# A change to a kernel

A Trainium2 kernel in raw Bass. Each change is traced through the code before it is run; then its result is given, and at the end why.

## The inputs

From the reference program:

~~~python
kernel_name = 'mk_xattn_ffn_d1_seqx_r4_11aa29'
~~~

The reference program's inputs, by name, type and shape:

~~~text
x: float32 [8, 512, 256]
ctx_2048: float32 [8, 512, 512]
mask_BxS2_fk1: float32 [8, 512]
L0_xattn_W_src: float32 [512, 512]
L0_xattn_b_src: float32 [512]
L0_xattn_W_tgt: float32 [256, 256]
L0_xattn_b_tgt: float32 [256]
L0_xattn_W_out: float32 [256, 512]
L0_xattn_b_out: float32 [256]
L0_ffn_gate_w: float32 [16, 256]
L0_ffn_w_gate: float32 [16, 256, 128]
L0_ffn_w_up: float32 [16, 256, 128]
L0_ffn_w_down: float32 [16, 128, 256]
L0_ffn_sw_gate: float32 [256, 128]
L0_ffn_sw_up: float32 [256, 128]
L0_ffn_sw_down: float32 [128, 256]
~~~

## The kernel

This version passes the check below. Parts that the changes do not touch are left out, as marked.

~~~python
from collections import Counter
from contextlib import ExitStack
import concourse.bass as bass
from concourse import mybir
F32 = mybir.dt.float32
F32R = mybir.dt.float32r
I32 = mybir.dt.int32
ALU = mybir.AluOpType
ACT = mybir.ActivationFunctionType
AX = mybir.AxisListType
B, S, D, F = 8, 512, 256, 512
HEADS, HD = 8, 32
E, H = 16, 128
NG = 2 * B
NU = 8 * NG
LN_EPS = 1e-5
# ... lines 17 to 23 stand in the diff
LAG = 2
NH = LAG + 1
N_LN1, N_LN2, N_GROWS, N_GATE = 24, 28, 18, 14
TODO = [(b, e) for b in range(B) for e in range(E + 1)]
def order():
    def chain(name, count, *key):
        return [(name, *key, i) for i in range(count)]
    out = []
    def run(c, k=None):
        k = len(c) if k is None else min(k, len(c))
        out.extend(c[:k])
        del c[:k]
    def pieces(g):
# ... lines 37 to 45 stand in the diff
        if j == 0:
            return [(0, [("mask_bias", b)]), *own]
        own.append((7.75, [("load_x", b + 2), ("load_mask", b + 2)] if b + 2 < B else []))
        if b + 1 < B:
            own += [((4.75, 5, 5.5, 6, 6.5, 7.5)[k], ahead(b + 1, k)) for k in range(6)]
        return own
    def ahead(b, part):
        if part >= 4:
            return [("turn_x", b, part - 4)]
# ... lines 55 to 60 stand in the diff
    run(ln, 8)
    out.append(("wt_hi",))
    out.extend(("ctx", 0, k) for k in range(4))
    out.append(("ws_hi",))
# ... lines 65 to 75 stand in the diff
    out += [*both_max(0, 0, range(4)), ("y", 0, 0, 0), *both_max(0, 1, range(4)), ("y", 0, 0, 1), ("shift", 0, 0)]
    run(ln)
# ... lines 78 to 90 stand in the diff
        if g + 1 < NG:
            when = [(t, n // 2, n % 2) for n, t in enumerate((0, 0.5, 1, 1.5, 2.5, 3.5, 4.5, 5.5))]
            if g == 0:
                when = [(min(t + 1, 7), h, p) for t, h, p in when]
            for at, h, p in when:
                slots[at] += both_max(g + 1, h, (2 * p, 2 * p + 1))
            slots[2.5 if g else 3.5].append(("shift", g + 1, 0))
            slots[7.5].append(("shift", g + 1, 1))
        if g + 2 < NG:
# ... lines 100 to 109 stand in the diff
            slots[6].append(("early_w", 1))
            for n in range(3, 8):
                slots[n + 0.75] += norm[:7]
                del norm[:7]
        if g == NG - 1:
            slots[0].append(("early_w", 2))
            slots[1].append(("turn_x2", 0, 0))
            slots[2].append(("turn_x2", 0, 1))
            slots[3].append(("early_w", 3))
            slots[4].append(("early_w", 4))
            slots[5.75] += gating[:1]
# ... lines 121 to 143 stand in the diff
    def load_c(upto):
        nonlocal cb
        while cb < min(upto, B * E) and cb // E in turned:
            out.append(("load_c", cb))
# ... lines 148 to 188 left out
COUNT = {}
_seen = Counter()
for _step in ORDER:
# ... lines 192 to 199 stand in the diff
BANK_BEFORE = dict(zip(RING3[3:], RING3)) | dict(zip(RING2[2:], RING2))
class Waiter:
    def __init__(self, engine):
        self.engine, self.passed = engine, {}
    def wait_ge(self, sem, value):
        if self.passed.get(sem.name, 0) < value:
            self.passed[sem.name] = value
            self.engine.wait_ge(sem, value)
def hi3(ah, al, bh, bl):
    return [(ah, bh), (ah, bl), (al, bh)]
def f32(ap):
    return ap.bitcast(F32)
def build(nc, x, ctxT, mask, WsT, bs_k, bs_v, WtT, bt, WoT, bo, gate, wg, wu, wd, ident, out):
    cscr = nc.dram_tensor("combine_scratch", (B, E, S), F32, kind="Internal").ap()
    with ExitStack() as top:
        made = {}
        def sem(name):
            if name not in made:
                made[name] = top.enter_context(nc.semaphore(name))
            return made[name]
        P = [top.enter_context(nc.psum_tensor(f"ps{i}", [128, 512], F32)) for i in range(4)]
        STP = [top.enter_context(nc.psum_tensor(f"pst{i}", [128, 2, 512], F32)) for i in range(2)]
        GP = [P[0][:, :], P[1][:, :], STP[1][:, 0, :], STP[1][:, 1, :]]
        YP = STP[0]
        at_first_end = ORDER.index(("first_ends",))
        early_steps = set(ORDER[:at_first_end])
        def bank(step):
            return P[BANK[step] + (0 if step in early_steps else 2)][:, :]
# ... lines 228 to 230 left out
        ID = sb("ident_sb", [128, 128])
        X1 = sb("x1", [128, 4 * B, D])
# ... lines 233 to 236 left out
        s1 = maker(p1)
        early_at = -(-nc.sbuf_base // 32) * 32
        CR = s1("ctx_raw", [128, 4, S])
        CH, CL = s1("ctx_h", [128, 4, S], F32R), s1("ctx_l", [128, 4, S], F32R)
        WSh, WSl = s1("wsrc_h", [128, 4, 512], F32R), s1("wsrc_l", [128, 4, 512], F32R)
        WTh, WTl = s1("wtgt_h", [128, 2, D], F32R), s1("wtgt_l", [128, 2, D], F32R)
        FB = s1("f_buf", [128, 2, S])
        PH = {n: s1(f"{n}_h", [128, S], F32R) for n in "qk"}
        PL = {n: s1(f"{n}_l", [128, S], F32R) for n in "qk"}
# ... lines 246 to 273 stand in the diff
            size = 4
            for n in shape[1:]:
# ... lines 276 to 290 left out
        HHB, HLB = s2("hh", [128, NH, S], F32R), s2("hl", [128, NH, S], F32R)
# ... lines 292 to 294 left out
        DNh, DNl = (WX[:, :, 1024 + D * n:1024 + D * n + D] for n in range(2))
        def count(*step):
            return COUNT[step]
        def bank_free(step):
            s = BANK_BEFORE.get(step)
# ... lines 300 to 307 stand in the diff
                return sem("y_add"), COUNT[s]
            if kind == "max":
                return sem("max"), COUNT[s]
            if kind == "shift":
# ... lines 312 to 321 stand in the diff
                return sem("x2_lo"), COUNT[s]
            if kind == "gating":
                return sem("gating"), N_GATE * s[1] + 1
            if kind == "turn_c":
                return sem("ct"), COUNT[s]
            return sem("o_add"), COUNT[s]
        def stacked(g, h):
# ... lines 329 to 334 stand in the diff
            return sem(f"ld_mask{b % 2}"), 16 * (b // 2 + 1)
        def row_loaded(g):
            return sem(f"bias_row{g % 2}"), 16 * (g // 2 + 1)
# ... lines 338 to 345 left out
        SMALL = 16 * 5
# ... lines 347 to 352 left out
        def load_mask(e, b):
# ... lines 354 to 357 left out
        def rows(ap, n):
            return ap.rearrange("(a n) -> a n", a=1).to_broadcast([128, n])
        def sync_program(engine):
            sp = Waiter(engine)
# ... lines 362 to 367 left out
            for step in ORDER:
                kind = step[0]
                if kind == "first_loads":
                    load_x(engine, 0)
                    engine.dma_start(ID[:, :], ident).then_inc(sem("ld_ident"), 16)
                    engine.dma_start(ws_raw[0], WsT[0:256, :].rearrange("(k p) o -> p k o", p=128)).then_inc(
                        sem("ld_ws0"), 16)
# ... lines 375 to 381 stand in the diff
                    load_mask(engine, 1)
                    engine.dma_start(wo_raw, WoT.rearrange("(k p) o -> p k o", p=128)).then_inc(sem("ld_wo"), 16)
                elif kind == "load_x":
                    if step[1] == 2:
                        sp.wait_ge(sem("ln1"), LN1)
# ... lines 387 to 393 stand in the diff
                    sp.wait_ge(sem("ctx_lo"), 4 * b)
                    load_ctx(engine, b)
                elif kind == "bias_row":
                    g = step[1]
                    sp.wait_ge(sem("ones"), 3)
                    sp.wait_ge(sem("mask_bias"), g // 2 + 1)
# ... lines 400 to 403 left out
                elif kind == "stack":
                    _, g, h = step
                    z, r = g % 2, slice(32 * h, 32 * h + 32)
                    n = sem(f"stack{z}{h}")
                    sp.wait_ge(sem("q_lo"), g + 1)
                    sp.wait_ge(sem("k_lo"), g + 1)
# ... lines 410 to 415 left out
                elif kind == "shift":
                    _, g, a = step
                    sp.wait_ge(sem("nm"), COUNT[step])
# ... lines 419 to 423 left out
                    sp.wait_ge(sem("q_lo"), NG)
                    sp.wait_ge(sem("k_lo"), NG)
                    sp.wait_ge(sem("v_f"), 2 * B)
                    sp.wait_ge(sem("k"), NG)
                    sp.wait_ge(sem("y_add"), COUNT["y", B - 1, 0, 1])
                    sp.wait_ge(sem("x_bo"), B)
                    sp.wait_ge(sem("mask_bias"), B)
# ... lines 431 to 442 left out
                    sp.wait_ge(sem("ct"), b + 1)
# ... lines 444 to 460 left out
        def tensor_program(engine):
# ... lines 462 to 467 left out
            def turns(parts, done):
                for n, (dst, src) in enumerate(parts):
                    k = src.shape[0]
                    ins = engine.transpose(dst, src, ID[0:k, 0:k])
                ins.then_inc(done, 1)
            def own_bank(step):
                free = bank_free(step)
                if free is not None:
                    pe.wait_ge(*free)
                return bank(step)
            pe.wait_ge(sem("ld_ident"), 16)
            for step in ORDER:
# ... lines 480 to 482 left out
                    pe.wait_ge(sem("ln1"), LN1 * (b + 1))
# ... lines 484 to 490 left out
                    pe.wait_ge(sem("wt_lo"), 1)
# ... lines 492 to 499 left out
                    pe.wait_ge(sem("ws_lo"), 2)
# ... lines 501 to 506 left out
                    pe.wait_ge(sem("ws_lo"), 2)
# ... lines 508 to 520 left out
                        pe.wait_ge(sem("ut_lo"), 2 * (b + 1))
# ... lines 522 to 529 left out
                elif kind == "max":
                    _, g, h, q = step
# ... lines 532 to 534 left out
                    ps = own_bank(step)
                    engine.matmul(ps, QS[0:97, z, h, 128 * q:128 * q + 128], KS[0:97, z, h, :], start=True,
                                  stop=True).then_inc(sem("s_max"), 1)
                elif kind == "shift":
                    _, g, a = step
                    pe.wait_ge(sem("max"), COUNT["max", g, 2 * a + 1, 3])
                    ps = own_bank(step)
                    turns([(ps[0:2, 128 * q:128 * q + 128], MX[:, g % 2, q, 2 * a:2 * a + 2]) for q in range(4)],
                          sem("mx_t"))
                elif kind == "scores":
# ... lines 545 to 551 left out
                    if n >= 2:
                        pe.wait_ge(sem("exp"), n - 1)
                    for i in range(2):
                        ins = engine.matmul(STP[n % 2][:, i, :], KS[0:98, z, 2 * a + i, 128 * k:128 * k + 128],
# ... lines 556 to 583 stand in the diff
                    turns([(gb[:, k, :], GW[:, 128 * k:128 * k + 128]) for k in range(2)], sem("gate_t"))
                elif kind == "turn_x2":
                    _, b, j = step
                    pe.wait_ge(sem("ln2"), LN2 * (b + 1) - 3)
                    ps = own_bank(step)
                    turns([(ps[:, 128 * q:128 * q + 128], XM[:, q, 128 * j:128 * j + 128]) for q in range(4)], sem("x2_t"))
                elif kind == "gating" and step[2] == 0:
# ... lines 591 to 594 left out
                    for q in range(4):
                        tok = slice(128 * q, 128 * q + 128)
                        ins = mms(lp[:, q, :], [y for k in range(2) for y in
                                                hi3(X2h[:, b % 2, k, tok], X2l[:, b % 2, k, tok], GTh[:, k, :], GTl[:, k, :])])
                    ins.then_inc(sem("logit"), 1)
                elif kind == "turn_c":
                    b = step[1]
                    pe.wait_ge(sem("gating"), N_GATE * (b + 1))
# ... lines 603 to 612 stand in the diff
                    b, e = TODO[n]
                    z = b % 2
# ... lines 615 to 622 left out
                elif kind == "down":
# ... lines 624 to 629 left out
                    for j in range(2):
                        o = slice(128 * j, 128 * j + 128)
                        ins = mms(YP[:, j, :], hi3(DNh[:, e, o], DNl[:, e, o], HHB[:, w, :], HLB[:, w, :]),
                                  start=e == 0, stop=e == E)
                    ins.then_inc(sem("dn"), 1)
                elif kind == "store":
                    _, b, half = step
# ... lines 637 to 640 left out
        def scalar_program(engine):
            act = Waiter(engine)
            def copy(dst, src, func=ACT.Copy, **kw):
                return engine.activation(dst, src, func, **kw)
            for step in ORDER:
# ... lines 646 to 652 left out
                elif kind == "ctx":
                    _, b, k = step
# ... lines 655 to 664 left out
                    act.wait_ge(sem("ld_wo"), 16)
                    copy(WOh[:, :, :], wo_raw).then_inc(sem("wo_hi"), 1)
                elif kind == "turn_x":
                    _, b, j = step
                    act.wait_ge(sem("x_t"), 2 * b + j + 1)
                    if b > 0:
                        act.wait_ge(sem("y"), COUNT["y", b - 1, 0, 1])
                        act.wait_ge(sem("q"), 2 * b)
                    copy(XTh[:, j, :], bank(step)).then_inc(sem("xt_hi"), 1)
                elif kind == "cut_q":
                    g = step[1]
                    act.wait_ge(sem("q_f"), g + 1)
# ... lines 677 to 690 stand in the diff
                        prev = [s for s in ORDER if s[0] == "shift"][COUNT[step] - 2]
                        act.wait_ge(*nm_loaded(prev[1], prev[2]))
                    copy(NM[:, :], bank(step)[0:2, :], scale=-1.0).then_inc(sem("nm"), 1)
                elif kind == "scores":
# ... lines 695 to 718 stand in the diff
                        act.wait_ge(*bank_free(step))
                    copy(bank(step)[0:E, 0:D], GW[:, :], ACT.Square, accum_out=GN[:, :]).then_inc(sem("gate_sq"), 1)
                elif step == ("grows", N_GROWS - 1):
                    act.wait_ge(sem("gate_t"), 1)
                    gb = bank(step)[:, 0:2 * E].rearrange("p (k e) -> p k e", k=2)
                    copy(GTh[:, :, :], gb).then_inc(sem("gate_hi"), 1)
                elif kind == "second_starts":
                    act.wait_ge(sem("ctx_lo"), 4 * B)
                    act.wait_ge(sem("q_lo"), NG)
                    act.wait_ge(sem("k_lo"), NG)
                    act.wait_ge(sem("v_f"), 2 * B)
                    act.wait_ge(sem("k"), NG)
                    act.wait_ge(sem("y_add"), COUNT["y", B - 1, 0, 1])
                    act.wait_ge(sem("x_bo"), B)
# ... lines 733 to 740 left out
                elif kind == "turn_x2":
                    _, b, j = step
# ... lines 743 to 746 left out
                elif kind == "gating" and step[2] == 0:
                    b = step[1]
                    act.wait_ge(sem("gating"), N_GATE * b + 1)
                    copy(SC[:, :, :], LG[:, :, :], ACT.Tanh, scale=0.5).then_inc(sem("tanh"), 1)
                elif kind == "turn_c":
                    b = step[1]
                    act.wait_ge(sem("c_t"), b + 1)
                    if b > 0:
# ... lines 755 to 765 stand in the diff
                    if n >= 2:
                        act.wait_ge(sem("hq"), n - 1)
                    copy(SG[:, n % 2, :], GP[2 * n % 4], ACT.Silu).then_inc(sem("silu"), 1)
# ... lines 769 to 783 left out
        def rsqrt(dve, done, at, tag, v, y, i):
            a, b = small[tag, "a"][:, :], small[tag, "b"][:, :]
            dve.wait_ge(done, at)
            if i == 0:
                ins = dve.engine.tensor_scalar(a.bitcast(I32), v.bitcast(I32), 1, None, ALU.arith_shift_right)
            elif i == 1:
                ins = dve.engine.tensor_scalar(y.bitcast(I32), a.bitcast(I32), -1, RSQRT_SEED, ALU.mult, ALU.add)
            elif i % 3 == 2:
                ins = dve.engine.scalar_tensor_tensor(out=a, in0=y, scalar=-0.5, in1=y, op0=ALU.mult, op1=ALU.mult)
            elif i % 3 == 0:
                ins = dve.engine.tensor_tensor(b, a, v, ALU.mult)
# ... lines 795 to 797 left out
        def vector_program(engine):
            dve = Waiter(engine)
            for step in ORDER:
# ... lines 801 to 803 left out
                    at, done = LN1 * b + i, sem("ln1")
# ... lines 805 to 826 left out
                    engine.tensor_tensor(WTl[:, :, :], wt_raw, f32(WTh[:, :, :]), ALU.subtract).then_inc(sem("wt_lo"), 1)
# ... lines 828 to 832 left out
                            sem("ws_lo"), 1)
                elif kind == "mask_bias":
# ... lines 835 to 838 left out
                    engine.tensor_scalar(MR[:, b % 2, :], MB[96:97, b % 2, :], 0.0, MASKED, ALU.is_equal,
                                         ALU.mult).then_inc(sem("mask_bias"), 1)
                elif kind == "turn_x":
                    _, b, j = step
# ... lines 843 to 877 stand in the diff
                    dve.wait_ge(sem("y"), COUNT[step])
                    if part == 0:
                        dve.wait_ge(sem("x_bo"), b + 1)
                    else:
                        dve.wait_ge(sem("y_add"), COUNT["y", b, 0, half])
                    engine.tensor_tensor(xs, bank(step).rearrange("p (n d) -> p n d", n=2), xs, ALU.add).then_inc(
                        sem("y_add"), 1)
                elif kind == "max":
                    _, g, h, q = step
                    dve.wait_ge(sem("s_max"), COUNT[step])
# ... lines 888 to 911 stand in the diff
                        dve.wait_ge(sem("gate_sq"), 1)
                        engine.tensor_scalar(GN[:, :], GN[:, :], 1e-30, None, ALU.max).then_inc(done, 1)
# ... lines 914 to 927 left out
                    dve.wait_ge(sem("q_lo"), NG)
                    dve.wait_ge(sem("x_bo"), B)
# ... lines 930 to 978 left out
                elif kind == "gating":
                    _, b, i = step
                    done, base = sem("gating"), N_GATE * b
# ... lines 982 to 1000 left out
                    elif i == 11:
                        dve.wait_ge(done, base + 11)
                        engine.reciprocal(TS8[:, :, :], TS8[:, :, :]).then_inc(done, 1)
                    elif i == 12:
                        engine.tensor_tensor(SC[:, :, :], SC[:, :, :], REP[:, :, :], ALU.subtract).then_inc(done, 1)
                    elif i == 13:
                        dve.wait_ge(done, base + 13)
# ... lines 1008 to 1016 stand in the diff
                    b, e = TODO[n]
                    w = n % 2
# ... lines 1019 to 1031 left out
                elif kind == "store":
                    _, b, half = step
# ... lines 1034 to 1040 left out
        def gpsimd_program(engine):
            pool = Waiter(engine)
            for step in ORDER:
                kind = step[0]
                if kind == "ones":
                    engine.memset(f32(QS[96:98, :, :, :]), 1.0).then_inc(sem("ones"), 1)
# ... lines 1047 to 1064 stand in the diff
                    engine.tensor_tensor(WOl[:, :, :], wo_raw, f32(WOh[:, :, :]), ALU.subtract).then_inc(sem("wo_lo"), 1)
# ... lines 1066 to 1078 stand in the diff
                    gl = GUl[:, e].rearrange("p a k h -> p (a k) h")
                    pool.wait_ge(sem("w_hi"), 2 * i + 1)
                    engine.tensor_tensor(gl, WR[:, e % NR, 0:4, :], f32(gh), ALU.subtract).then_inc(sem("w_lo"), 1)
                    pool.wait_ge(sem("w_hi"), 2 * i + 2)
                    engine.tensor_tensor(DNl[:, e, :], WR[:, e % NR, 4:6, :].rearrange("p a b -> p (a b)"),
                                         f32(DNh[:, e, :]), ALU.subtract).then_inc(sem("w_lo"), 1)
# ... lines 1085 to 1091 left out
def kernel(x, ctx_2048, mask_BxS2_fk1, L0_xattn_W_src, L0_xattn_b_src, L0_xattn_W_tgt, L0_xattn_b_tgt,
# ... lines 1093 to 1099 left out
    ins = {
        "x": c(a(x).reshape(B * S, D)),
        "ctxT": c(a(ctx_2048).reshape(B * S, F).T),
# ... lines 1103 to 1109 stand in the diff
        "bo": c(a(L0_xattn_b_out)),
        "gate": c(a(L0_ffn_gate_w)),
# ... lines 1112 to 1123 left out
~~~

## The check

Each version is built for the chip and then run in the instruction-level simulator with its race detector on. The run must end, and the outputs must be finite and agree with the reference within bounds. A version can fail by a data race, a semaphore race, a deadlock, NaN or inf, wrong values, a read of memory that it has not written, or a refusal by the build. The simulator fills memory that was never written with NaN and refuses most reads of bytes that still belong to an earlier tile.

## Change 1, to the kernel above

~~~diff
--- before.py
+++ after.py
@@ -17,7 +17,8 @@
 L2_EPS = 1e-12
 MASKED = -1e30
 RSQRT_SEED = 0x5F3759DF
-NB = 4
+NB = 6
+SLOTS = (0, 1, 2, 3, 4, 5, 0, 1, 4, 5, 2, 3, 0, 1, 4, 5)
 NR = 3
 NC = 4
 NEARLY = 5
@@ -37,9 +38,9 @@
         if g >= NG:
             return []
         b, j = divmod(g, 2)
-        own = [(0, [("q", g)]), (0.5, [("cut_q", g)]), (1.25, [("k", g)]),
-               (1.5, [("cut_k", g), ("bias_row", g), ("stack", g, 0), ("stack", g, 1)] if g < 2 else
-                [("cut_k", g), ("stack", g, 0), ("stack", g, 1)]),
+        own = [(0, [("q", g)]), (0.5, [("cut_q", g)]), (1.25, [("k", g), ("cut_k", g)]),
+               (1.5, [("bias_row", g), ("stack", g, 0), ("stack", g, 1)] if g < 2 else
+                [("stack", g, 0), ("stack", g, 1)]),
                (3.5, [("stack", g, 2)]),
                (5.5, [("stack", g, 3)] if g < 2 else [("bias_row", g), ("stack", g, 3)]),
                (3, [("y", b, 0, j)]), (2, [("v", b, j)])]
@@ -55,6 +56,8 @@
         return [("ctx", b, part)] + ([("load_ctx", b + 1)] if part == 3 and b + 1 < B else [])
     def both_max(g, h, qs):
         return [("max", g, h, q) for q in qs]
+    def ln1_of(b):
+        return chain("ln1", N_LN1, b) + [("x_bo", b)]
     out.append(("first_loads",))
     out.append(("ones",))
     ln = chain("ln1", N_LN1, 0)
@@ -65,11 +68,12 @@
     run(ln)
     out += [("load_x", 2), ("load_ctx", 1), ("wt_lo",), ("mask_bias", 0), ("turn_x", 0, 0), ("turn_x", 0, 1),
             ("ws_lo",), ("wo",)]
-    ln = chain("ln1", N_LN1, 1)
+    ln = ln1_of(1)
     run(ln, 6)
     out += [("q", 0), ("cut_q", 0)]
     run(ln, 10)
-    out += [("k", 0), ("cut_k", 0), ("bias_row", 0), *[("stack", 0, h) for h in range(4)]]
+    out += [("k", 0), ("cut_k", 0), ("bias_row", 0), *[("stack", 0, h) for h in range(4)], ("bo",),
+            ("x_bo", 0)]
     for half in range(2):
         out.append(("v", 0, half))
         run(ln, 6)
@@ -78,13 +82,12 @@
     out += [*both_max(0, 2, range(4)), ("q", 1)]
     for n in range(2):
         out.append(("scores", n))
-    out += [("k", 1), ("cut_q", 1), ("cut_k", 1), ("load_mask", 2), ("bias_row", 1), ("stack", 1, 0), ("stack", 1, 1),
+    out += [("k", 1), ("cut_k", 1), ("cut_q", 1), ("load_mask", 2), ("bias_row", 1), ("stack", 1, 0), ("stack", 1, 1),
             *both_max(0, 3, range(4)), ("shift", 0, 1), ("stack", 1, 2), ("stack", 1, 3)]
     for k in range(6):
         out += ahead(1, k)
     grows = chain("grows", N_GROWS)
     norm, gating = chain("ln2", N_LN2, 0), chain("gating", N_GATE, 0)
-    late = []
     for g in range(NG):
         b, j = divmod(g, 2)
         slots = {n / 4: [] for n in range(32)}
@@ -100,10 +103,17 @@
             for at, p in pieces(g + 2):
                 slots[min(at + 2, 7.25) if g == 0 and at < 7.25 else at] += p
         if g > 0:
-            slots[5].append(("turn_u", (g - 1) // 2, (g - 1) % 2))
+            slots[0.5].append(("turn_s", g - 1))
+            slots[1.75] += [("turn_r", g - 1), ("cut_u", g - 1)]
+        slots[0.25].append(("e_add", g, 0, 0))
+        slots[1.25].append(("e_add", g, 0, 1))
+        slots[3.75].append(("e_add", g, 1, 0))
+        slots[5.25].append(("e_add", g, 1, 1))
+        slots[4.75].append(("attend", g, 0))
+        slots[7.25].append(("attend", g, 1))
         if j == 0 and b > 0:
-            slots[6].append(("y", b - 1, 1, 0))
-            slots[7].append(("y", b - 1, 1, 1))
+            slots[5].append(("y", b - 1, 1, 0))
+            slots[6].append(("y", b - 1, 1, 1))
         if g == NG - 2:
             slots[2.25].append(("second_starts",))
             slots[4].append(("early_w", 0))
@@ -121,23 +131,17 @@
             slots[6] += gating[1:6]
             slots[6.75] += gating[6:11]
             slots[7.5] += gating[11:]
-        c = grows if g == 1 else chain("ln1", N_LN1, b + 2) if j == 0 and b + 2 < B else []
+        c = grows if g == 1 else ln1_of(b + 2) if j == 0 and b + 2 < B else []
         for s in range(8):
             n = 8 * g + s
             out.extend(slots[s])
             if n + 2 < NU:
                 out.append(("scores", n + 2))
-            out.extend(slots[s + 0.25] + slots[s + 0.5])
-            out.append(("attend", n))
-            if late:
-                out.append(late.pop(0))
-            if n % 4 == 3:
-                late.append(("finish", n))
-            out.extend(slots[s + 0.75])
+            out.extend(slots[s + 0.25] + slots[s + 0.5] + slots[s + 0.75])
             run(c, 4)
         run(c)
-    out += late
-    out += [("turn_u", B - 1, 1), ("turn_c", 0), ("y", B - 1, 1, 0), ("y", B - 1, 1, 1), ("first_ends",)]
+    out += [("turn_s", NG - 1), ("turn_c", 0), ("turn_r", NG - 1), ("cut_u", NG - 1), ("y", B - 1, 1, 0),
+            ("y", B - 1, 1, 1), ("first_ends",)]
     cb, split = 0, NEARLY
     turned = {0}
     tail = []
@@ -192,8 +196,8 @@
     _seen[_step[0]] += 1
     COUNT[_step] = _seen[_step[0]]
 RING3 = [s for s in ORDER[:ORDER.index(("first_ends",))]
-         if s[0] in ("q", "k", "v", "y", "max", "shift", "turn_x", "turn_u", "finish", "turn_x2", "turn_c")
-         or s in (("gating", 0, 0), ("grows", 0), ("grows", N_GROWS - 1))]
+         if s[0] in ("q", "k", "v", "y", "max", "shift", "turn_x", "turn_s", "turn_r", "turn_x2", "turn_c", "bo")
+         or s[0] == "attend" and s[2] == 1 or s in (("gating", 0, 0), ("grows", 0), ("grows", N_GROWS - 1))]
 RING2 = [s for s in ORDER[ORDER.index(("first_ends",)):]
          if s[0] in ("turn_x2", "turn_c", "store") or (s[0] == "gating" and s[2] == 0)]
 BANK = {s: i % 3 for i, s in enumerate(RING3)} | {s: i % 2 for i, s in enumerate(RING2)}
@@ -246,28 +250,28 @@
         XTh, XTl = s1("xt_h", [128, 2, S], F32R), s1("xt_l", [128, 2, S], F32R)
         XN = s1("xn", [128, 4, D])
         MB = s1("mask_rows", [128, 2, S])
-        BV, BO = s1("bv_rows", [128, D]), s1("bo_rows", [128, D])
+        BVB, BO = s1("bv_cols", [128, 2, 128]), s1("bo_rows", [128, D])
         late_at = nc.sbuf_base
         WOh, WOl = s1("wout_h", [128, 4, D], F32R), s1("wout_l", [128, 4, D], F32R)
         QS, KS = s1("q_stack", [128, 2, 4, S], F32R), s1("k_stack", [128, 2, 4, S], F32R)
-        VB = s1("v_buf", [128, 2, 4, HEADS, 64])
+        VB = s1("v_buf", [128, 2, 4, HEADS, HD])
         EB = s1("e_buf", [128, NB, 2, S])
-        UB = s1("u_buf", [128, 4, D])
-        BK, BT = s1("bk", [128, 2]), s1("bt", [128, 2])
-        OS = s1("o_sb", [128, 2, S])
-        MR = s1("mask_bias_rows", [97, 2, S], F32R)[96:97, :, :]
+        ES = s1("e_sums", [128, 2, 2, S])
+        UB, OS, SS = s1("u_buf", [128, S]), s1("o_sb", [128, S]), s1("sum_sb", [128, S])
+        ON = s1("ones_sb", [128, 128])
+        BK, BT, BV = s1("bk", [128, 2]), s1("bt", [128, 2]), s1("bv", [128, 2])
+        shift_rows = s1("shift_rows", [97, 2, S], F32R)
+        MR, NM = shift_rows[96:97, :, :], shift_rows[0:2, 0, :]
         MX = s1("mx", [128, 2, 4, 4])
-        NM = s1("nm", [2, S], F32R)
         ST1, MV1, RS1 = s1("st1", [128, 4, 6]), s1("mv1", [128, 4, 2]), s1("rs1", [128, 4])
         VE1 = s1("ve1", [128, 4])
-        RU = s1("ru", [128, 4, 2, 1])
+        RU = s1("ru", [128, 4, 4, 1])
         GW = s1("gate_sb", [E, D])
         GN, GR = s1("gate_n", [E, 1]), s1("gate_r", [E, 1])
         UTh, UTl = s1("ut_h", [128, 2, S], F32R), s1("ut_l", [128, 2, S], F32R)
         wt_raw = EB[:, 0, :, :].rearrange("p a b -> p (a b)")[:, 0:512].rearrange("p (k o) -> p k o", k=2)
         wo_raw = EB[:, 1, :, :].rearrange("p a b -> p (a b)").rearrange("p (k o) -> p k o", k=4)
-        ws_raw = [FB[:, :, :].rearrange("p a b -> p (a b)").rearrange("p (k o) -> p k o", k=2),
-                  UB[:, :, :].rearrange("p t d -> p (t d)").rearrange("p (k o) -> p k o", k=2)]
+        ws_raw = [EB[:, n, :, :].rearrange("p a b -> p (a b)").rearrange("p (k o) -> p k o", k=2) for n in (2, 3)]
         place = [early_at]
         def s2(name, shape, dt=F32):
             t = nc.alloc_sbuf_tensor_at(name, shape, dt, offset=place[0])
@@ -300,8 +304,12 @@
             if s is None:
                 return None
             kind = s[0]
-            if kind in ("q", "k"):
-                return sem(f"{kind}_f"), COUNT[s]
+            if kind == "q":
+                return sem("q_f"), COUNT[s]
+            if kind == "k":
+                return sem("k_lo"), COUNT[s]
+            if kind == "bo":
+                return sem("bo"), 1
             if kind == "v":
                 return sem("v_f"), COUNT[s]
             if kind == "y":
@@ -312,10 +320,12 @@
                 return sem("nm"), COUNT[s]
             if kind == "turn_x":
                 return sem("xt_lo"), COUNT[s]
-            if kind == "turn_u":
-                return sem("ut_lo"), COUNT[s]
-            if kind == "finish":
-                return sem("o_norm"), 2 * COUNT[s]
+            if kind == "attend":
+                return sem("s_sb"), s[1] + 1
+            if kind == "turn_s":
+                return sem("recip"), COUNT[s]
+            if kind == "turn_r":
+                return sem("u_norm"), COUNT[s]
             if kind == "grows":
                 return (sem("gate_sq"), 1) if s[1] == 0 else (sem("gate_lo"), 1)
             if kind == "turn_x2":
@@ -329,6 +339,8 @@
             return sem(f"stack{g % 2}{h}"), 96 * (g // 2 + 1)
         def scores_done(g, h):
             return sem("s_t"), COUNT["scores", 8 * g + 4 * (h // 2) + 3]
+        def burst_done(g, part):
+            return sem("av"), 2 * g + part + 1
         def x_loaded(b):
             return sem(f"ld_x{b % 2}"), 16 * (b // 2 + 1)
         def mask_loaded(b):
@@ -375,7 +387,7 @@
                     engine.dma_start(ws_raw[1], WsT[256:512, :].rearrange("(k p) o -> p k o", p=128)).then_inc(
                         sem("ld_ws1"), 16)
                     load_mask(engine, 0)
-                    for dst, src in ((BT, bt), (BK, bs_k), (BV, rows(bs_v, D)), (BO, rows(bo, D)),
+                    for dst, src in ((BT, bt), (BK, bs_k), (BV, bs_v), (BO, rows(bo, D)),
                                      (GW, gate)):
                         engine.dma_start(dst[:, :], src).then_inc(sem("ld_small"), 16)
                     load_x(engine, 1)
@@ -387,7 +399,8 @@
                     load_x(engine, step[1])
                 elif kind == "load_mask":
                     b = step[1]
-                    sp.wait_ge(sem("k_f"), count("k", 2 * b - 3))
+                    sp.wait_ge(sem("q_f"), count("q", 2 * b - 3))
+                    sp.wait_ge(sem("mask_bias"), b - 1)
                     load_mask(engine, b)
                 elif kind == "load_ctx":
                     b = step[1]
@@ -556,28 +569,45 @@
                                             QS[0:98, z, 2 * a + i, :], start=True, stop=True)
                     ins.then_inc(sem("s_t"), 1)
                 elif kind == "attend":
-                    n = step[1]
-                    g, a, k = n // 8, n // 4 % 2, n % 4
-                    b, hh = g // 2, 4 * (g % 2) + 2 * a
+                    _, g, part = step
+                    b, hh = g // 2, 4 * (g % 2)
                     pe.wait_ge(sem("v_f"), 2 * (b + 1))
-                    pe.wait_ge(sem("exp"), n + 1)
-                    if k == 0 and n >= 4:
-                        pe.wait_ge(sem("o_sb"), n // 4)
-                    for i in range(2):
-                        ins = engine.matmul(P[3][64 * i:64 * i + 64, :], VB[:, b % 2, k, hh + i, :],
-                                            EB[:, n % NB, i, :], start=k == 0, stop=k == 3)
+                    if part == 0 and g > 0:
+                        pe.wait_ge(sem("o_sb"), g)
+                    for k in (0, 1) if part == 0 else (2, 3):
+                        pe.wait_ge(sem("exp"), 8 * g + 4 + k + 1)
+                        for i in range(4):
+                            ins = engine.matmul(P[3][32 * i:32 * i + 32, :], VB[:, b % 2, k, hh + i, :],
+                                                EB[:, SLOTS[(8 * g + 4 * (i // 2) + k) % 16], i % 2, :],
+                                                start=k == 0, stop=k == 3)
+                    if part == 1:
+                        ps = own_bank(step)
+                        for i in range(4):
+                            engine.matmul(ps[32 * i:32 * i + 32, :], ON[:, 0:32],
+                                          EB[:, SLOTS[(8 * g + 4 * (i // 2) + 3) % 16], i % 2, :],
+                                          start=True, stop=False)
+                        pe.wait_ge(sem("e_add"), COUNT["e_add", g, 1, 1])
+                        for i in range(4):
+                            ins = engine.matmul(ps[32 * i:32 * i + 32, :], ON[:, 0:32], ES[:, i // 2, i % 2, :],
+                                                start=False, stop=True)
                     ins.then_inc(sem("av"), 1)
-                elif kind == "finish":
-                    i = step[1] // 4
-                    pe.wait_ge(sem("o_sb"), i + 1)
+                elif kind == "turn_s":
+                    g = step[1]
+                    pe.wait_ge(sem("s_sb"), g + 1)
                     ps = own_bank(step)
-                    turns([(ps[:, 128 * q:128 * q + 128], OS[:, i % 2, 128 * q:128 * q + 128]) for q in range(4)],
-                          sem("o_t"))
-                elif kind == "turn_u":
-                    _, b, j = step
-                    pe.wait_ge(sem("o_norm"), 2 * 2 * (2 * b + j + 1))
+                    turns([(ps[:, 128 * q:128 * q + 128], SS[:, 128 * q:128 * q + 128]) for q in range(4)], sem("s_turned"))
+                elif kind == "turn_r":
+                    g = step[1]
+                    pe.wait_ge(sem("spread"), g + 1)
                     ps = own_bank(step)
-                    turns([(ps[:, 128 * q:128 * q + 128], UB[:, q, 128 * j:128 * j + 128]) for q in range(4)], sem("u_t"))
+                    turns([(ps[:, 128 * q:128 * q + 128], SS[:, 128 * q:128 * q + 128]) for q in range(4)], sem("r_turned"))
+                elif kind == "bo":
+                    pe.wait_ge(sem("ld_wo"), 16)
+                    pe.wait_ge(sem("bv_cols"), 2)
+                    ps = own_bank(step)
+                    for k in range(2):
+                        ins = engine.matmul(ps[:, 0:D], BVB[:, k, :], wo_raw[:, 2 + k, :], start=k == 0, stop=k == 1)
+                    ins.then_inc(sem("bo_t"), 1)
                 elif kind == "grows" and step[1] == N_GROWS - 1:
                     pe.wait_ge(sem("gate_n"), N_GROWS - 4)
                     gb = own_bank(step)[:, 0:2 * E].rearrange("p (k e) -> p k e", k=2)
@@ -603,10 +633,10 @@
                     ps = own_bank(step)
                     turns([(ps[0:E, 128 * q:128 * q + 128], LG[:, q, :]) for q in range(4)], sem("c_t"))
                 elif kind == "first_ends":
-                    for s in RING3[-3:]:
-                        pe.wait_ge(*{"y": (sem("y_add"), COUNT["y", B - 1, 1, 1]), "turn_c": (sem("ct"), 1),
-                                     "turn_u": (sem("ut_lo"), 2 * B)}[s[0]])
-                    pe.wait_ge(sem("o_sb"), NU // 4)
+                    pe.wait_ge(sem("y_add"), COUNT["y", B - 1, 1, 1])
+                    pe.wait_ge(sem("ct"), 1)
+                    pe.wait_ge(sem("u_norm"), NG)
+                    pe.wait_ge(sem("o_sb"), NG)
                     pe.wait_ge(sem("exp"), NU)
                 elif kind == "gate_up":
                     n = step[1]
@@ -677,14 +707,22 @@
                     if g > 0:
                         for h in range(4):
                             act.wait_ge(*stacked(g - 1, h))
-                    copy(PH["q"][:, :], FB[:, 0, :]).then_inc(sem("q_hi"), 1)
+                    copy(PH["q"][:, :], FB[:, g % 2, :]).then_inc(sem("q_hi"), 1)
                 elif kind == "cut_k":
                     g = step[1]
-                    act.wait_ge(sem("k_f"), g + 1)
+                    act.wait_ge(sem("k"), g + 1)
+                    act.wait_ge(sem("ld_small"), SMALL)
                     if g > 0:
                         for h in range(4):
                             act.wait_ge(*stacked(g - 1, h))
-                    copy(PH["k"][:, :], FB[:, 1, :]).then_inc(sem("k_hi"), 1)
+                    copy(PH["k"][:, :], bank(("k", g)), ACT.Identity, bias=BK[:, g % 2:g % 2 + 1]).then_inc(sem("k_hi"), 1)
+                elif kind == "v":
+                    _, b, half = step
+                    act.wait_ge(sem("v"), COUNT[step])
+                    if b >= 2:
+                        act.wait_ge(*burst_done(2 * b - 3, 1))
+                    copy(VB[:, b % 2, 2 * half:2 * half + 2, :, :].rearrange("p n h d -> p (n h d)"), bank(step)).then_inc(
+                        sem("v_f"), 1)
                 elif kind == "shift":
                     act.wait_ge(sem("mx_t"), COUNT[step])
                     if COUNT[step] > 1:
@@ -695,24 +733,34 @@
                     n = step[1]
                     act.wait_ge(sem("s_t"), n + 1)
                     if n < NB:
+                        act.wait_ge(sem("wt_lo"), 1)
+                        act.wait_ge(sem("ws_lo"), 2)
                         act.wait_ge(sem("wo_lo"), 1)
+                        act.wait_ge(sem("bo_t"), 1)
                     else:
-                        act.wait_ge(sem("av"), n - NB + 1)
-                    copy(EB[:, n % NB, :, :], STP[n % 2][:, :, :], ACT.Exp, scale=HD ** -0.5).then_inc(sem("exp"), 1)
-                elif kind == "attend":
-                    n = step[1]
-                    if n % 4 == 3:
-                        i = n // 4
-                        act.wait_ge(sem("av"), n + 1)
-                        if i >= 2:
-                            act.wait_ge(sem("o_t"), i - 1)
-                        copy(OS[:, i % 2, :], P[3][:, :]).then_inc(sem("o_sb"), 1)
-                elif kind == "turn_u":
-                    _, b, j = step
-                    act.wait_ge(sem("u_t"), 2 * b + j + 1)
-                    if b > 0:
-                        act.wait_ge(sem("y"), COUNT["y", b - 1, 1, 1])
-                    copy(UTh[:, j, :], bank(step)).then_inc(sem("ut_hi"), 1)
+                        m = max(m for m in range(n) if SLOTS[m % 16] == SLOTS[n % 16])
+                        act.wait_ge(*burst_done(m // 8, m % 4 // 2))
+                        if m % 4 < 3:
+                            act.wait_ge(sem("e_add"), COUNT["e_add", m // 8, m // 4 % 2, m % 4 // 2])
+                    copy(EB[:, SLOTS[n % 16], :, :], STP[n % 2][:, :, :], ACT.Exp, scale=HD ** -0.5).then_inc(sem("exp"), 1)
+                elif kind == "attend" and step[2] == 1:
+                    g = step[1]
+                    act.wait_ge(*burst_done(g, 1))
+                    if g > 0:
+                        act.wait_ge(sem("u_norm"), g)
+                    copy(SS[:, :], bank(step)).then_inc(sem("s_sb"), 1)
+                    copy(OS[:, :], P[3][:, :]).then_inc(sem("o_sb"), 1)
+                elif kind == "turn_s":
+                    g = step[1]
+                    act.wait_ge(sem("recip"), g + 1)
+                    copy(SS[:, :].rearrange("p (q h d) -> p q h d", q=4, h=4),
+                         RU[:, :, :, :].to_broadcast([128, 4, 4, HD])).then_inc(sem("spread"), 1)
+                elif kind == "cut_u":
+                    g = step[1]
+                    act.wait_ge(sem("u_norm"), g + 1)
+                    if g >= 2:
+                        act.wait_ge(sem("y"), COUNT["y", g // 2 - 1, 1, 1])
+                    copy(UTh[:, g % 2, :], UB[:, :]).then_inc(sem("ut_hi"), 1)
                 elif step == ("grows", 0):
                     act.wait_ge(sem("ld_small"), SMALL)
                     if bank_free(step) is not None:
@@ -755,11 +803,10 @@
                         act.wait_ge(sem("st_ct"), 16 * b)
                     copy(CT[:, :], bank(step)[0:E, :]).then_inc(sem("ct"), 1)
                 elif kind == "first_ends":
-                    act.wait_ge(sem("av"), NU)
-                    act.wait_ge(sem("o_norm"), NU // 2)
+                    act.wait_ge(sem("av"), 2 * NG)
+                    act.wait_ge(sem("u_norm"), NG)
                     act.wait_ge(sem("y_add"), COUNT["y", B - 1, 1, 1])
-                    act.wait_ge(sem("u_t"), 2 * B)
-                    act.wait_ge(sem("o_t"), NU // 4)
+                    act.wait_ge(sem("ut_lo"), NG)
                 elif kind == "gate_up":
                     n = step[1]
                     act.wait_ge(sem("gu"), 2 * n + 1)
@@ -843,35 +890,30 @@
                     dve.wait_ge(sem("xt_hi"), 2 * b + j + 1)
                     engine.tensor_tensor(XTl[:, j, :], bank(step), f32(XTh[:, j, :]), ALU.subtract).then_inc(
                         sem("xt_lo"), 1)
-                elif kind in ("q", "k"):
+                elif kind == "q":
                     g = step[1]
                     b, j = divmod(g, 2)
-                    fb, bias = (0, BT) if kind == "q" else (1, BK)
-                    dve.wait_ge(sem(kind), g + 1)
+                    dve.wait_ge(sem("q"), g + 1)
                     dve.wait_ge(*mask_loaded(b))
                     dve.wait_ge(sem("ld_small"), SMALL)
-                    if kind == "q":
-                        dve.wait_ge(*((sem("ws_lo"), 2) if g == 0 else (sem("q_lo"), g)))
-                    else:
-                        dve.wait_ge(*((sem("ws_lo"), 2) if g == 0 else (sem("k_lo"), g)))
-                    engine.scalar_tensor_tensor(out=FB[:, fb, :], in0=bank(step), scalar=bias[:, j:j + 1],
-                                                in1=MB[:, b % 2, :], op0=ALU.add, op1=ALU.mult).then_inc(sem(f"{kind}_f"), 1)
+                    if g >= 2:
+                        dve.wait_ge(sem("q_lo"), g - 1)
+                    engine.scalar_tensor_tensor(out=FB[:, g % 2, :], in0=bank(step), scalar=BT[:, j:j + 1],
+                                                in1=MB[:, b % 2, :], op0=ALU.add, op1=ALU.mult).then_inc(sem("q_f"), 1)
                 elif kind == "cut_k":
                     g = step[1]
                     dve.wait_ge(sem("k_hi"), g + 1)
-                    engine.tensor_tensor(PL["k"][:, :], FB[:, 1, :], f32(PH["k"][:, :]), ALU.subtract).then_inc(
-                        sem("k_lo"), 1)
-                elif kind == "v":
-                    _, b, half = step
-                    dve.wait_ge(sem("v"), COUNT[step])
-                    dve.wait_ge(sem("ld_small"), SMALL)
-                    dve.wait_ge(sem("ones"), 3)
-                    if b >= 2:
-                        dve.wait_ge(sem("av"), 16 * (b - 1))
-                    bv = BV[:, :].rearrange("p (a h d) -> p a h d", a=1, h=HEADS).to_broadcast([128, 2, HEADS, HD])
-                    engine.tensor_tensor(VB[:, b % 2, 2 * half:2 * half + 2, :, 0:HD],
-                                         bank(step).rearrange("p (n h d) -> p n h d", n=2, h=HEADS), bv,
-                                         ALU.add).then_inc(sem("v_f"), 1)
+                    engine.scalar_tensor_tensor(out=PL["k"][:, :], in0=bank(("k", g)), scalar=BK[:, g % 2:g % 2 + 1],
+                                                in1=f32(PH["k"][:, :]), op0=ALU.add, op1=ALU.subtract).then_inc(
+                                                    sem("k_lo"), 1)
+                elif kind == "bo":
+                    for k in range(2):
+                        dve.wait_ge(sem("ld_small"), SMALL)
+                        dve.wait_ge(sem("ones"), 3)
+                        engine.tensor_scalar(BVB[:, k, :], ON[:, :], BV[:, k:k + 1], None, ALU.mult).then_inc(
+                            sem("bv_cols"), 1)
+                    dve.wait_ge(sem("bo_t"), 1)
+                    engine.tensor_tensor(BO[:, :], bank(step)[:, 0:D], BO[:, :], ALU.add).then_inc(sem("bo"), 1)
                 elif kind == "y":
                     _, b, part, half = step
                     xs = X1[:, 4 * b + 2 * half:4 * b + 2 * half + 2, :]
@@ -888,24 +930,20 @@
                     if g >= 2:
                         dve.wait_ge(sem("mx_t"), COUNT["shift", g - 2, h // 2])
                     engine.tensor_reduce(MX[:, g % 2, q, h:h + 1], bank(step), AX.X, ALU.max).then_inc(sem("max"), 1)
-                elif kind == "finish":
-                    i = step[1] // 4
-                    g, a = i // 2, i % 2
-                    o = bank(step).rearrange("p (q h c) -> p q h c", q=4, h=2)
-                    at = 128 * (g % 2) + 64 * a
-                    dst = UB[:, :, at:at + 64].rearrange("p q (h d) -> p q h d", h=2)
-                    dve.wait_ge(sem("o_t"), i + 1)
-                    engine.reciprocal(RU[:, :, :, :], o[:, :, :, HD:HD + 1]).then_inc(sem("o_norm"), 1)
-                    dve.wait_ge(sem("o_norm"), 2 * i + 1)
-                    if g >= 2:
-                        dve.wait_ge(sem("u_t"), g - 1)
-                    engine.tensor_tensor(dst, o[:, :, :, 0:HD], RU[:, :, :, :].to_broadcast([128, 4, 2, HD]),
-                                         ALU.mult).then_inc(sem("o_norm"), 1)
-                elif kind == "turn_u":
-                    _, b, j = step
-                    dve.wait_ge(sem("ut_hi"), 2 * b + j + 1)
-                    engine.tensor_tensor(UTl[:, j, :], bank(step), f32(UTh[:, j, :]), ALU.subtract).then_inc(
-                        sem("ut_lo"), 1)
+                elif kind == "turn_s":
+                    g = step[1]
+                    dve.wait_ge(sem("s_turned"), g + 1)
+                    if g > 0:
+                        dve.wait_ge(sem("spread"), g)
+                    engine.reciprocal(RU[:, :, :, :], bank(step).rearrange("p (q h d) -> p q h d", q=4, h=4)[:, :, :, 0:1]
+                                      ).then_inc(sem("recip"), 1)
+                elif kind == "turn_r":
+                    g = step[1]
+                    dve.wait_ge(sem("r_turned"), g + 1)
+                    dve.wait_ge(sem("o_sb"), g + 1)
+                    if g > 0:
+                        dve.wait_ge(sem("ut_lo"), g)
+                    engine.tensor_tensor(UB[:, :], bank(step), OS[:, :], ALU.mult).then_inc(sem("u_norm"), 1)
                 elif kind == "grows":
                     i, done = step[1], sem("gate_n")
                     if i == 1:
@@ -1008,9 +1046,8 @@
                         engine.tensor_tensor(LG[:, :, :], SC[:, :, :], TS8[:, :, :].to_broadcast([128, 4, E]),
                                              ALU.mult).then_inc(done, 1)
                 elif kind == "first_ends":
-                    dve.wait_ge(sem("av"), NU)
-                    dve.wait_ge(sem("o_t"), NU // 4)
-                    dve.wait_ge(sem("u_t"), 2 * B)
+                    dve.wait_ge(sem("av"), 2 * NG)
+                    dve.wait_ge(sem("ut_lo"), NG)
                     dve.wait_ge(sem("y"), COUNT["y", B - 1, 1, 1])
                 elif kind == "gate_up":
                     n = step[1]
@@ -1047,18 +1084,18 @@
                     pool.wait_ge(sem("ones"), 1)
                     engine.memset(f32(KS[96:98, :, :, :]), 1.0).then_inc(sem("ones"), 1)
                     pool.wait_ge(sem("ones"), 2)
-                    engine.memset(VB[:, :, :, :, HD:64], 1.0).then_inc(sem("ones"), 1)
+                    engine.memset(ON[:, :], 1.0).then_inc(sem("ones"), 1)
                 elif kind == "ctx":
                     _, b, k = step
                     pool.wait_ge(sem("ctx_hi"), 4 * b + k + 1)
                     engine.tensor_tensor(CL[:, k, :], CR[:, k, :], f32(CH[:, k, :]), ALU.subtract).then_inc(
                         sem("ctx_lo"), 1)
-                elif kind == "ln1" and step[2] == N_LN1 - 1:
+                elif kind == "x_bo":
                     b = step[1]
                     xs = X1[:, 4 * b:4 * b + 4, :]
                     bo4 = BO[:, :].rearrange("p (a d) -> p a d", a=1).to_broadcast([128, 4, D])
                     pool.wait_ge(sem("ln1"), LN1 * (b + 1))
-                    pool.wait_ge(sem("ld_small"), SMALL)
+                    pool.wait_ge(sem("bo"), 1)
                     engine.tensor_tensor(xs, xs, bo4, ALU.add).then_inc(sem("x_bo"), 1)
                 elif kind == "wo":
                     pool.wait_ge(sem("wo_hi"), 1)
@@ -1066,13 +1103,31 @@
                 elif kind == "cut_q":
                     g = step[1]
                     pool.wait_ge(sem("q_hi"), g + 1)
-                    engine.tensor_tensor(PL["q"][:, :], FB[:, 0, :], f32(PH["q"][:, :]), ALU.subtract).then_inc(
+                    engine.tensor_tensor(PL["q"][:, :], FB[:, g % 2, :], f32(PH["q"][:, :]), ALU.subtract).then_inc(
                         sem("q_lo"), 1)
+                elif kind == "e_add":
+                    _, g, a, i = step
+                    n = 8 * g + 4 * a
+                    pool.wait_ge(sem("exp"), n + 2 + i)
+                    if i == 0:
+                        if g > 0:
+                            pool.wait_ge(*burst_done(g - 1, 1))
+                        first = EB[:, SLOTS[n % 16], :, :]
+                    else:
+                        pool.wait_ge(sem("e_add"), COUNT["e_add", g, a, 0])
+                        first = ES[:, a, :, :]
+                    engine.tensor_tensor(ES[:, a, :, :], first, EB[:, SLOTS[(n + 1 + i) % 16], :, :], ALU.add).then_inc(
+                        sem("e_add"), 1)
+                elif kind == "cut_u":
+                    g = step[1]
+                    pool.wait_ge(sem("ut_hi"), g + 1)
+                    engine.tensor_tensor(UTl[:, g % 2, :], UB[:, :], f32(UTh[:, g % 2, :]), ALU.subtract).then_inc(
+                        sem("ut_lo"), 1)
                 elif kind == "first_ends":
-                    pool.wait_ge(sem("av"), NU)
-                    pool.wait_ge(sem("u_t"), 2 * B)
+                    pool.wait_ge(sem("av"), 2 * NG)
+                    pool.wait_ge(sem("u_norm"), NG)
                     pool.wait_ge(sem("y"), COUNT["y", B - 1, 1, 1])
-                    pool.wait_ge(sem("ut_lo"), 2 * B)
+                    pool.wait_ge(sem("ut_hi"), NG)
                 elif kind == "split_w":
                     e, i = step[1], W_AT[step[1]] - 1
                     gh = GUh[:, e].rearrange("p a k h -> p (a k) h")
@@ -1103,7 +1158,7 @@
         "mask": c(a(mask_BxS2_fk1)),
         "WsT": c(a(L0_xattn_W_src).T),
         "bs_k": c(a(L0_xattn_b_src)[0:D].reshape(2, 128).T),
-        "bs_v": c(a(L0_xattn_b_src)[D:2 * D]),
+        "bs_v": c(a(L0_xattn_b_src)[D:2 * D].reshape(2, 128).T),
         "WtT": c(a(L0_xattn_W_tgt).T),
         "bt": c(a(L0_xattn_b_tgt).reshape(2, 128).T),
         "WoT": c(a(L0_xattn_W_out).T),
~~~

### Trace

**Step 1, inventory.**
- Constants: `NB` 4→6, new `SLOTS`.
- Order: `cut_k` joins `k`; `ln1_of` appends `x_bo`; `bo` is new; `finish`/`turn_u` give way to `turn_s`, `turn_r`, `cut_u`; `e_add` is new; `attend` becomes two bursts per g; `y` part 1 moves to 5 and 6.
- Ring and `bank_free`: new kinds `bo`, `attend` part 1, `turn_s`, `turn_r`; `k` is freed by `k_lo`.
- Buffers: `BVB`, `VB` 32 wide, `EB` six slots, `ES`, `UB`/`OS`/`SS` [128,S], `ON`, `BV` [128,2], `NM` inside `shift_rows`, `RU` [128,4,4,1]. `ws_raw` moves to EB slots 2 and 3.
- SP: `bs_v` load, `load_mask` waits.
- PE: bursts, sum matmuls, two turns, `bo`, end waits.
- ACT: `cut_k` from PSUM, `v`, exp waits, `SS`/`OS`, spread, `cut_u`.
- DVE: `q` into `FB[g%2]`, `cut_k`, `bo`, reciprocal, product.
- Pool: `ON`, `x_bo`, `e_add`, `UTl`. Host: `bs_v` reshaped to two columns.

**Step 2, can exp overwrite an EB slot still in use?** Units 0..5 take slots 0..5. Unit 6 takes 0 (m=0), 7 takes 1 (m=1), 8 takes 4 (m=4), 9 takes 5 (m=5), 10 takes 2 (m=2), 11 takes 3, 12 takes 0 (m=6), 13 takes 1 (m=7), 14 takes 4 (m=8), 15 takes 5 (m=9). Next period: 16 (m=12), 18 (m=10), 20 (m=14), 22 (m=16). The burst reading m is `m % 4 // 2`, matching k in (0,1) and (2,3). `e_add` i=0 reads units n and n+1, i=1 reads n+2; the wait `m % 4 < 3` with index `m%4//2` names exactly those. Unit k=3 is read only by burst 1's matmuls. Every reader is awaited.

**Step 3, do those waits close a cycle?** exp(6) waits av≥1. PE gets scores(6) at s=4, then attend(0,0) at 4.75, which needs exp 6, that is unit 5, issued at s=3. Between them PE has only a max pair, whose banks are freed by steps earlier in ORDER. exp(8), issued at s=6, needs burst (0,0). exp(10), at g=1 s=0, needs burst (0,1) at 7.25 of g=0. exp(14), at g=1 s=4, needs burst (1,0), whose last need is exp 14 in count, unit 13, issued at s=3. exp(16) at s=6 has m=12, burst (1,0). Burst (g,1) needs exp 8g+8 and e_add(g,1,1), placed at 5.25, which needs exp 8g+7. Last trip g=15: units 126 and 127 are issued at s=4 and s=5. No cycle.

**Step 4, sums.** ES[a] = units 0+1+2. `own_bank` gets ones·(unit 3) with start and ones·ES without, so all four k are counted. The four starts go to partitions 0, 32, 64, 96: by the Trainium skill on PSUM, first_mm clears one bank in the quadrants written, so heads do not clear each other. The same holds for P[3], whose k=0 starts precede later k. P[3] reuse waits `o_sb` ≥ g. ES overwrite waits `burst_done(g - 1, 1)`; i=1 waits the count of i=0.

**Step 5, normalising.** Sum rows 32i..32i+31 all hold head i's sum. Turned, element `[:, q, h, 0]` is the token's sum; RU is spread over 32 and turned back; product with OS has features on partitions, the layout of UTh[:, g%2]. SS: ACT writes after u_norm ≥ g; PE reads (s_turned), DVE recip, ACT rewrites after recip, PE reads after spread. OS rewrite also follows u_norm. RU rewrite waits spread g. UB rewrite waits ut_lo g, which follows ut_hi. UTh rewrite for g≥2 waits the last `y` of batch g//2-1: cut_u(2) runs in loop 3, after y(0,1,1) in loop 2 slot 6. y(0,1,0) at loop 2 slot 5 needs ut_lo 2, from cut_u(1) at 1.75. Good.

**Step 6, k from PSUM.** ACT writes the high part with bias, DVE waits k_hi, then reads PSUM plus one SBUF tensor and a [P,1] bias, which is legal. No simultaneous bank access. `k_lo` frees the bank after both readings. The multiply by mask is gone for k. Is the result changed? Masked keys carry -1e30 in the bias row, in both the max and the scores, so a finite k there is absorbed. For an entirely masked batch both forms leave -1e30. A mask other than 0/1 would differ; `is_equal` against 0.0 suggests binary.

**Step 7, q and masks.** FB[g%2] is rewritten after q_lo ≥ g-1, which is group g-2. `load_mask(b)` waits q_f of group 2b-3 and mask_bias b-1: all MB readers now that k no longer reads it.

**Step 8, v and bias.** VB is 2·8·32=512 per half, fitting the bank. Rewrite for b≥2 waits burst (2b-3,1), the last reader of batch b-2; it lies in the preceding loop. Dropping bv is made up by `bo`: BVB columns are all bv chunk k, times wo rows 256+128k, added to BO. Weights of a softmax sum to one, so this equals bv through Wo, given that part 1 uses k 2 and 3 (that line is left out). `x_bo` waits `bo`; x_bo(0) precedes x_bo(1) in ORDER and y(0,0,0). The pred of `bo` in the ring is turn_x(0,1), freed by xt_lo. ON is written before `ones` 3, waited by DVE, and reaches PE through bv_cols.

**Step 9, aliased raw weights.** EB slots 0..3 hold wt, wo and ws. For n<6 exp waits wt_lo, ws_lo 2, wo_lo and bo_t, covering ACT, DVE, Pool and PE readers.

**Step 10, DVE no longer evacuates v; does it still trail PE's reads of ctx before the second phase?** It waits `y` of (7,0,1) at slot 3, issued by PE after v(7,1) at slot 2, and matmuls complete in program order. SP and ACT wait v_f. Closed.

**Step 11, end waits.** av totals 32=2·NG, u_norm and ut_lo 16. ut_lo at DVE covers UB's Pool read. PE waits y_add, ct, u_norm and o_sb; s_sb precedes u_norm. Early turn_x2 and gating banks were recycled through the ring. Left-out SP lines could name an old semaphore; nothing printed shows it.

**Step 12, space.** ID+X1 is 33280. Early: 8192+16384+16384+4096+4096+8192+8192+4096+4096+2048=75776. Late: WO 8192, stacks 32768, VB 8192, EB 24576, ES 8192, UB/OS/SS 6144, ON 512, shift rows 4096, UT 8192, GW 1024, small about 544: 102432. Sum 211488 against about 208 KiB, leaving about 1,300 bytes, with four lines (233–236) unseen. Growth is about 4.6 KiB. The early region keeps its size, since BVB replaces BV byte for byte. It fits on the printed lines, though narrowly.

**Step 13, weighing.** No printed line gives a fault. The riskiest access is exp over a recycled EB slot, closed by `act.wait_ge(*burst_done(m // 8, m % 4 // 2))` with the e_add wait. The remaining doubts are space and unseen lines. The forecast is a pass.

Verdict before the run: it passes the check (chance of passing: 80 in 100).

### Result

The version passed the check. It also gave the right result on a Trainium2 chip.

## Why change 1 passed

A near version failed with a data race:

~~~text
RaceCondition: Single-core race (core 0)
READ(x1) without proper synchronization with prior op WRITE(x1) which is Pool instruction #16, but this READ is only synchronized with Pool instructions through #15.
Prior Instruction I-12214 :  PL TensorTensor out=[dt.float32@x1_set:[[8192, 128], [1, 1024]]] in=[dt.float32@x1_set:[[8192, 128], [1, 1024]], dt.float32@bo_rows_set:[[256, 128], [0, 4], [1, 256]]] op=AluOpType.add  update:S[x_bo]++1
Current Instruction I-9228 : DVE TensorTensor wait:S[x_bo]>=1 out=[dt.float32@x1_set:[[8192, 128], [1, 512]]] in=[dt.float32@ps2_set:[[512, 128], [1, 512]], dt.float32@x1_set:[[8192, 128], [1, 512]]] op=AluOpType.add  update:S[y_add]++1
~~~

From that version to this one:

~~~diff
--- before.py
+++ after.py
@@ -39,7 +39,7 @@
             return []
         b, j = divmod(g, 2)
-        own = [(0, [("q", g)]), (0.5, [("cut_q", g)]), (1.25, [("k", g)]),
-               (1.5, [("cut_k", g), ("bias_row", g), ("stack", g, 0), ("stack", g, 1)] if g < 2 else
-                [("cut_k", g), ("stack", g, 0), ("stack", g, 1)]),
+        own = [(0, [("q", g)]), (0.5, [("cut_q", g)]), (1.25, [("k", g), ("cut_k", g)]),
+               (1.5, [("bias_row", g), ("stack", g, 0), ("stack", g, 1)] if g < 2 else
+                [("stack", g, 0), ("stack", g, 1)]),
                (3.5, [("stack", g, 2)]),
                (5.5, [("stack", g, 3)] if g < 2 else [("bias_row", g), ("stack", g, 3)]),
@@ -73,14 +73,15 @@
     out += [("q", 0), ("cut_q", 0)]
     run(ln, 10)
-    out += [("k", 0), ("cut_k", 0), ("bias_row", 0), *[("stack", 0, h) for h in range(4)]]
+    out += [("k", 0), ("cut_k", 0), ("bias_row", 0), *[("stack", 0, h) for h in range(4)], ("bo",),
+            ("x_bo", 0)]
     for half in range(2):
         out.append(("v", 0, half))
         run(ln, 6)
-    out += [("bo",), ("x_bo", 0), *both_max(0, 0, range(4)), ("y", 0, 0, 0), *both_max(0, 1, range(4)), ("y", 0, 0, 1), ("shift", 0, 0)]
+    out += [*both_max(0, 0, range(4)), ("y", 0, 0, 0), *both_max(0, 1, range(4)), ("y", 0, 0, 1), ("shift", 0, 0)]
     run(ln)
     out += [*both_max(0, 2, range(4)), ("q", 1)]
     for n in range(2):
         out.append(("scores", n))
-    out += [("k", 1), ("cut_q", 1), ("cut_k", 1), ("load_mask", 2), ("bias_row", 1), ("stack", 1, 0), ("stack", 1, 1),
+    out += [("k", 1), ("cut_k", 1), ("cut_q", 1), ("load_mask", 2), ("bias_row", 1), ("stack", 1, 0), ("stack", 1, 1),
             *both_max(0, 3, range(4)), ("shift", 0, 1), ("stack", 1, 2), ("stack", 1, 3)]
     for k in range(6):
~~~

`ln1_of` puts `("x_bo", b)` at the end of batch b's layer-norm chain, and `y` waits only for a count of `x_bo`, so Pool must add the bias row to batch 0 before batch 1. The chain for batch 1 has 24 + 1 = 25 entries. `run(ln, 6)` and `run(ln, 10)` emit 16. The first pass of the `v` loop brings that to 22, and the second emits the last three, `("x_bo", 1)` among them. Here `("bo",), ("x_bo", 0)` stand before that loop, so count 1 means batch 0.

The near version placed them after the loop. Pool then ran `x_bo` for batch 1 first, and its increment met the `wait:S[x_bo]>=1` of DVE I-9228, the `y` of batch 0. The message shows this: I-12214 writes the 1024 elements of batch 0 in `x1` as Pool instruction #16, while the read is synchronized only through #15. Both Pool adds wait for `bo`, and the printed PE and DVE code for `bo` waits for neither add, so this order makes a race and not a deadlock.

The rule comes from the code and the message: a counted wait names the n-th increment in Pool's order, not a batch. The `cut_k` moves also differ between the versions but do not touch `x_bo`.

The trace in hindsight. The forecast was right. Step 8 holds the deciding order, "x_bo(0) precedes x_bo(1) in ORDER"; it is true but was stated without the count 16, 22, 25 that proves it. Step 13 ranked the recycled EB slots as riskiest, while the near version broke at `x_bo`. The total of step 12 recounts to 211488 bytes, about 1,300 under the limit of about 208 KiB. Step 8 leaned on a left-out line for the part 1 weights, step 11 on left-out SP lines, step 12 on four unseen lines, and step 6 on a guess that the mask is binary; the pass settles these for the check's inputs, and the chip's right result agrees.

To carry over. When a step with a per-batch counted semaphore is appended to a chain that is emitted in fixed-size pieces, add up the pieces and check that batch 0's step is emitted before batch 1's.
